# A change to a kernel

A Trainium2 kernel in Tile for eight cores. Each change is traced through the code before it is run; then its result is given, and at the end why.

## The inputs

From the reference program:

~~~python
kernel_name = 'mk_recurrent_d1_jaxref_r4_b42087'
~~~

The reference program's inputs, by name, type and shape, before any split over the cores:

~~~text
L0_attn_hidden_states: bfloat16 [4, 512, 1024]
L0_attn_Wq: bfloat16 [1024, 1024]
L0_attn_Wk: bfloat16 [1024, 1024]
L0_attn_Wv: bfloat16 [1024, 1024]
L0_attn_Wo: bfloat16 [1024, 1024]
L0_ffn_weight: bfloat16 [1024, 1024]
L0_ffn_bias: bfloat16 [1024]
L0_ffn_gate_w: bfloat16 [8, 1024]
L0_ffn_in_channel_scale: bfloat16 [8, 1024]
L0_ffn_out_channel_scale: bfloat16 [8, 1024]
~~~

## The kernel

This version passes the check below.

~~~python
import numpy as np
import ml_dtypes
import concourse.bass as bass
import concourse.tile as tile
from concourse import mybir
from concourse.libnrt import (
    PhysicalAddress,
    get_dma_mask_from_physical,
    logical_to_physical_core_id,
)
BF = mybir.dt.bfloat16
F32 = mybir.dt.float32
ACT = mybir.ActivationFunctionType
ALU = mybir.AluOpType
AX = mybir.AxisListType
POOL = mybir.EngineType.Pool
SP = mybir.EngineType.SP
def input_shard_spec():
    batch = ("core_a", "core_b")
    return {
        "L0_attn_hidden_states": (batch, None, None),
        "L0_attn_Wq": (None, "hbm"),
        "L0_attn_Wk": (None, "hbm"),
        "L0_attn_Wv": (None, "hbm"),
        "L0_attn_Wo": (None, "hbm"),
        "L0_ffn_weight": ("hbm", None),
        "L0_ffn_bias": ("hbm",),
        "L0_ffn_out_channel_scale": (None, "hbm"),
    }
def _tables():
    inv = 1.0 / 10000.0 ** (np.arange(0, 64, 2, dtype=np.float32) / 64)
    ang = np.arange(512, dtype=np.float32)[None, :] * inv[:, None].astype(np.float32)
    cs = np.stack([np.cos(ang), np.sin(ang)], axis=1)
    return np.tile(cs, (4, 1, 1)).astype(ml_dtypes.bfloat16)
def kernel(tc: tile.TileContext, ins: dict, outs: list) -> None:
    nc = tc.nc
    out = outs[0]
    x = ins["L0_attn_hidden_states"]
    cs_dram = nc.inline_tensor(_tables(), name="rot_tables")
    id_dram = nc.inline_tensor(np.eye(128, dtype=ml_dtypes.bfloat16), name="ident128")
    from contextlib import ExitStack
    with ExitStack() as st:
        cst = st.enter_context(tc.sbuf_pool(name="cst", bufs=1))
        wk = st.enter_context(tc.sbuf_pool(name="wk", bufs=2))
        pmm = st.enter_context(tc.psum_pool(name="pmm", bufs=2))
        ps_ = st.enter_context(tc.psum_pool(name="ps", bufs=4))
        pt_ = st.enter_context(tc.psum_pool(name="pt", bufs=2))
        peerT = [cst.tile([128, 4, 128], BF, name=f"peerT{q}") for q in range(4)]
        gath = [cst.tile([128, 8, 512], BF, name=f"gath{q}") for q in range(4)]
        x_sb = [cst.tile([128, 1024], BF, name=f"x{t}") for t in range(4)]
        Wv = cst.tile([128, 8, 512], BF, name="Wv")
        Wq = cst.tile([128, 8, 512], BF, name="Wq")
        Wk = cst.tile([128, 8, 512], BF, name="Wk")
        Wo_own = cst.tile([128, 4, 512], BF, name="Wo_own")
        Wo_peer = cst.tile([128, 4, 512], BF, name="Wo_peer")
        wt = [cst.tile([128, 1024], BF, name=f"wt{i}") for i in range(4)]
        gate = cst.tile([8, 1024], BF, name="gate")
        ics = cst.tile([8, 1024], BF, name="ics")
        ocs = cst.tile([8, 512], BF, name="ocs")
        bias_b = cst.tile([128, 512], BF, name="bias_b")
        cs = cst.tile([128, 2, 512], BF, name="cs")
        ident = cst.tile([128, 128], BF, name="ident")
        for t in range(4):
            nc.sync.dma_start(x_sb[t][:], x[0, t * 128:(t + 1) * 128, :])
        nc.scalar.dma_start(ident[:], id_dram[:, :])
        nc.scalar.dma_start(gate[:], ins["L0_ffn_gate_w"][:, :])
        def wview(w):
            return w[:, :].rearrange("(k p) c -> p k c", p=128)
        for hh in range(2):
            nc.sync.dma_start(Wv[:, hh * 4:hh * 4 + 4, :], wview(ins["L0_attn_Wv"])[:, hh * 4:hh * 4 + 4, :])
        nc.sync.dma_start(Wk[:], wview(ins["L0_attn_Wk"]))
        nc.scalar.dma_start(cs[:], cs_dram[:, :, :])
        nc.sync.dma_start(Wq[:], wview(ins["L0_attn_Wq"]))
        nc.scalar.dma_start(ics[:], ins["L0_ffn_in_channel_scale"][:, :])
        nc.scalar.dma_start(ocs[:], ins["L0_ffn_out_channel_scale"][:, :])
        nc.scalar.dma_start(bias_b[:], ins["L0_ffn_bias"][:].rearrange("(a c) -> a c", a=1).broadcast_to([128, 512]))
        for i in range(4):
            nc.sync.dma_start(wt[i][:], ins["L0_ffn_weight"][i * 128:(i + 1) * 128, :])
        pid = nc.sync.partition_id()
        half = nc.sync.snap(pid % 2)
        wo = ins["L0_attn_Wo"]
        nc.sync.dma_start(Wo_own[:], wo[bass.ds(half * 512, 512), :].rearrange("(k p) c -> p k c", p=128))
        nc.sync.dma_start(Wo_peer[:], wo[bass.ds(512 - half * 512, 512), :].rearrange("(k p) c -> p k c", p=128))
        shared = [t[:] for t in peerT] + [t[:] for t in gath]
        cc = st.enter_context(tc.collective(replica_groups=[list(range(8))], shared_outs=shared, sems=8))
        eps = cst.tile([128, 1], F32, name="eps")
        nc.vector.memset(eps[:], 1e-5)
        vaug = [cst.tile([128, 8, 65], BF, name=f"vaug{t}") for t in range(4)]
        for t in range(4):
            nc.gpsimd.memset(vaug[t][:, :, 64:65], 1.0)
        xnT = cst.tile([128, 8, 512], BF, name="xnT")
        for t in range(4):
            stt = wk.tile([128, 2, 6], F32, name="stt")
            for c in range(2):
                nc.vector.bn_stats(stt[:, c, :], x_sb[t][:, c * 512:(c + 1) * 512])
            mv = wk.tile([128, 2], F32, name="mv")
            nc.vector.bn_aggr(mv[:], stt[:])
            rs = wk.tile([128, 1], F32, name="rs")
            nc.scalar.activation(rs[:], mv[:, 1:2], ACT.Sqrt, bias=eps[:])
            nc.vector.reciprocal(rs[:], rs[:])
            xn = wk.tile([128, 1024], BF, name="xn")
            nc.vector.tensor_scalar(xn[:], x_sb[t][:], mv[:, 0:1], rs[:], op0=ALU.subtract, op1=ALU.mult)
            pst = ps_.tile([128, 8, 128], BF, name="s")
            for k in range(8):
                nc.tensor.transpose(pst[:, k, :], xn[:, k * 128:(k + 1) * 128], ident[:])
            if t % 2 == 0:
                nc.scalar.copy(xnT[:, :, t * 128:(t + 1) * 128], pst[:])
            else:
                nc.vector.tensor_copy(xnT[:, :, t * 128:(t + 1) * 128], pst[:])
        gT = cst.tile([128, 8, 8], BF, name="gT")
        pst = pt_.tile([128, 8, 8], BF, name="t")
        for k in range(8):
            nc.tensor.transpose(pst[:, k, :], gate[:, k * 128:(k + 1) * 128], ident[0:8, 0:8])
        nc.vector.tensor_copy(gT[:], pst[:])
        for t in range(4):
            mm = pmm.tile([128, 512], F32, name="mm")
            for k in range(8):
                nc.tensor.matmul(mm[:], lhsT=xnT[:, k, t * 128:(t + 1) * 128], rhs=Wv[:, k, :], start=(k == 0), stop=(k == 7))
            nc.scalar.copy(vaug[t][:, :, 0:64], mm[:].rearrange("p (h d) -> p h d", d=64))
        lg = pt_.tile([128, 4, 8], F32, name="t")
        for t in range(4):
            for k in range(8):
                nc.tensor.matmul(lg[:, t, :], lhsT=xnT[:, k, t * 128:(t + 1) * 128], rhs=gT[:, k, :], start=(k == 0), stop=(k == 7))
        mx = cst.tile([128, 4], F32, name="mx")
        nc.vector.tensor_reduce(mx[:], lg[:], axis=AX.X, op=ALU.max)
        ex = cst.tile([128, 4, 8], F32, name="ex")
        nc.vector.tensor_tensor(ex[:], lg[:], mx[:].unsqueeze(2).broadcast_to([128, 4, 8]), op=ALU.subtract)
        nc.scalar.activation(ex[:], ex[:], ACT.Exp)
        sm = cst.tile([128, 4], F32, name="sm")
        nc.vector.tensor_reduce(sm[:], ex[:], axis=AX.X, op=ALU.add)
        nc.vector.reciprocal(sm[:], sm[:])
        rt = cst.tile([128, 4, 8], BF, name="rt")
        nc.vector.tensor_tensor(rt[:], ex[:], sm[:].unsqueeze(2).broadcast_to([128, 4, 8]), op=ALU.mult)
        rT = cst.tile([8, 512], BF, name="rT")
        prt = pt_.tile([8, 512], BF, name="t")
        for t in range(4):
            nc.tensor.transpose(prt[:, t * 128:(t + 1) * 128], rt[:, t, :], ident[:])
        nc.vector.tensor_copy(rT[:], prt[:])
        rot = {}
        PT = {}
        def proj(nm, W, g):
            raw = wk.tile([128, 2, 512], BF, name="raw")
            for e in range(2):
                mm = pmm.tile([128, 512], F32, name="mm")
                for k in range(8):
                    nc.tensor.matmul(mm[:], lhsT=W[:, k, g * 256 + e:(g + 1) * 256:2], rhs=xnT[:, k, :], start=(k == 0), stop=(k == 7))
                nc.scalar.copy(raw[:, e, :], mm[:])
            t1 = wk.tile([128, 2, 512], BF, name="t1")
            t2 = wk.tile([128, 2, 512], BF, name="t2")
            nc.vector.tensor_tensor(t1[:], raw[:], cs[:, 0:1, :].broadcast_to([128, 2, 512]), op=ALU.mult)
            nc.vector.tensor_tensor(t2[:], raw[:], cs[:, 1:2, :].broadcast_to([128, 2, 512]), op=ALU.mult)
            r = cst.tile([128, 2, 512], BF, name=f"rot_{nm}{g}")
            for e in range(2):
                nc.vector.tensor_tensor(r[:, e, :], t1[:, e, :], t2[:, 1 - e, :], op=ALU.add)
            rot[nm, g] = r
        def scores(g):
            for kt in range(4):
                N = 512 - kt * 128
                P = cst.tile([128, 4, N], BF, name=f"P{g}{kt}")
                PT[g, kt] = P
                sp = [ps_.tile([128, 512], F32, name="s") for _ in range(4)]
                for e in range(2):
                    for h in range(4):
                        rows = slice(32 * h, 32 * h + 32)
                        nc.tensor.matmul(
                            sp[h][:, 0:N],
                            lhsT=rot["k", g][rows, e, kt * 128:(kt + 1) * 128],
                            rhs=rot["q", g][rows, e, kt * 128:512],
                            start=(e == 0), stop=(e == 1), tile_position=(32 * h, 0),
                        )
                for h in range(4):
                    nc.scalar.activation(P[:, h, :], sp[h][:, 0:N], ACT.Exp, scale=0.125)
                nc.gpsimd.affine_select(
                    P[:, :, 0:128], P[:, :, 0:128], pattern=[[0, 4], [1, 128]],
                    compare_op=ALU.is_ge, fill=0.0, base=0, channel_multiplier=-1,
                )
        for g in range(2):
            proj("k", Wk, g)
            proj("q", Wq, g)
            scores(g)
        wbT = cst.tile([128, 8, 512], BF, name="wbT")
        for i in range(4):
            pst = ps_.tile([128, 8, 128], BF, name="s")
            for k in range(8):
                nc.tensor.transpose(pst[:, k, :], wt[i][:, k * 128:(k + 1) * 128], ident[:])
            nc.scalar.activation(wbT[:, :, i * 128:(i + 1) * 128], pst[:], ACT.Sign)
        xs = cst.tile([128, 8, 512], BF, name="xs")
        for k in range(8):
            pi = ps_.tile([128, 512], F32, name="s")
            nc.tensor.matmul(pi[:], lhsT=ics[:, k * 128:(k + 1) * 128], rhs=rT[:], start=True, stop=True)
            nc.vector.tensor_tensor(xs[:, k, :], pi[:], xnT[:, k, :], op=ALU.mult)
        osc = cst.tile([128, 4, 512], BF, name="osc")
        for t in range(4):
            po = ps_.tile([128, 512], F32, name="s")
            nc.tensor.matmul(po[:], lhsT=rT[:, t * 128:(t + 1) * 128], rhs=ocs[:], start=True, stop=True)
            nc.scalar.copy(osc[:, t, :], po[:])
        zz = {}
        def ffn(t):
            mm = pmm.tile([128, 512], F32, name="mm")
            for k in range(8):
                nc.tensor.matmul(mm[:], lhsT=xs[:, k, t * 128:(t + 1) * 128], rhs=wbT[:, k, :], start=(k == 0), stop=(k == 7))
            u = wk.tile([128, 512], F32, name="u")
            nc.vector.tensor_tensor(u[:], mm[:], osc[:, t, :], op=ALU.mult)
            nc.vector.tensor_tensor(u[:], u[:], bias_b[:], op=ALU.add)
            th = wk.tile([128, 512], F32, name="th")
            nc.scalar.activation(th[:], u[:], ACT.Tanh, scale=0.5)
            z = cst.tile([128, 512], F32, name=f"z{t}")
            nc.vector.scalar_tensor_tensor(z[:], th[:], 1.0, u[:], op0=ALU.add, op1=ALU.mult)
            zz[t] = z
        attT = {}
        def av(t):
            at = wk.tile([128, 8, 64], BF, name="at")
            for g in range(2):
                pa = pt_.tile([128, 4, 65], F32, name="t")
                for h in range(4):
                    for kt in range(t + 1):
                        o = (t - kt) * 128
                        nc.tensor.matmul(pa[:, h, :], lhsT=PT[g, kt][:, h, o:o + 128], rhs=vaug[kt][:, g * 4 + h, :], start=(kt == 0), stop=(kt == t))
                rc = wk.tile([128, 4, 1], F32, name="rc")
                nc.vector.reciprocal(rc[:], pa[:, :, 64:65])
                nc.vector.tensor_tensor(at[:, g * 4:(g + 1) * 4, :], pa[:, :, 0:64], rc[:].broadcast_to([128, 4, 64]), op=ALU.mult)
            aT = cst.tile([128, 4, 128], BF, name=f"aT{t}")
            pst = pt_.tile([128, 4, 128], BF, name="t")
            flat = at[:].rearrange("p h d -> p (h d)")
            for i in range(4):
                nc.tensor.transpose(pst[:, i, :], flat[:, i * 128:(i + 1) * 128], ident[:])
            nc.scalar.copy(aT[:], pst[:])
            attT[t] = aT
            for arm in tc.SwitchCoreId([POOL], n=256):
                n4 = arm.node_id_4
                me = arm.pa.phys
                ph = logical_to_physical_core_id(arm.logical ^ 1, n4)
                tgt = PhysicalAddress.from_phys(ph, node_id=n4)
                mask = get_dma_mask_from_physical(me, ph)
                assert mask == 0xFFFF
                cc.remote_dma(
                    peerT[t][:], aT[:], remote_sem=cc.sems[t],
                    pid=tgt.pnc, routing_id=tgt.rid, dma_engine_mask=mask,
                )
            cc.wait_inc(cc.sems[t], 16, acquire=[peerT[t][:]])
        def oproj(t):
            mm = pmm.tile([128, 512], F32, name="mm")
            for i in range(4):
                nc.tensor.matmul(mm[:], lhsT=attT[t][:, i, :], rhs=Wo_own[:, i, :], start=(i == 0), stop=False)
            for i in range(4):
                nc.tensor.matmul(mm[:], lhsT=peerT[t][:, i, :], rhs=Wo_peer[:, i, :], start=False, stop=(i == 3))
            y = wk.tile([128, 512], F32, name="y")
            nc.vector.scalar_tensor_tensor(y[:], mm[:], 0.5, zz[t][:], op0=ALU.mult, op1=ALU.mult)
            res = cst.tile([128, 512], BF, name=f"res{t}")
            off = nc.vector.snap(nc.vector.partition_id() % 2 * 512) if t == 0 else halfoff[0]
            halfoff[0] = off
            nc.vector.tensor_tensor(res[:], y[:], x_sb[t][:, bass.ds(off, 512)], op=ALU.add)
            for arm in tc.SwitchCoreId([POOL, SP], n=256):
                lg_ = arm.logical
                rank = lg_ % 8
                n4 = arm.node_id_4
                base = lg_ - rank
                me = arm.pa.phys
                ph = logical_to_physical_core_id(base, n4)
                tgt = PhysicalAddress.from_phys(ph, node_id=n4)
                cc.remote_dma(
                    gath[t][:, rank, :], res[:], remote_sem=cc.sems[4 + t],
                    pid=tgt.pnc, routing_id=tgt.rid,
                    dma_engine_mask=get_dma_mask_from_physical(me, ph),
                )
                if rank == 0:
                    total = sum(
                        bin(get_dma_mask_from_physical(logical_to_physical_core_id(base + r, n4), ph)).count("1")
                        for r in range(8)
                    )
                    cc.wait_inc(cc.sems[4 + t], total, acquire=[gath[t][:]])
                    nc.sync.dma_start(
                        out[:, t * 128:(t + 1) * 128, :].rearrange("b p c -> p b c"),
                        gath[t][:].rearrange("p (b h) c -> p b (h c)", b=4),
                    )
        halfoff = [None]
        av(0)
        ffn(0)
        av(1)
        oproj(0)
        ffn(1)
        av(2)
        oproj(1)
        ffn(2)
        av(3)
        oproj(2)
        ffn(3)
        oproj(3)
~~~

## The check

Each version is built for the chip and then run in the instruction-level simulator with its race detector on. The run must end, and the outputs must be finite and agree with the reference within bounds. A version can fail by a data race, a semaphore race, a deadlock, NaN or inf, wrong values, a read of memory that it has not written, or a refusal by the build. The simulator fills memory that was never written with NaN and refuses most reads of bytes that still belong to an earlier tile. Tile gives a tile its slot at its first write; tiles of one tag take their slots in the order in which the code first writes them, while other ready work may be reordered; a deadlock over slots is found when the kernel is built.

## Change 1, to the kernel above

~~~diff
--- before.py
+++ after.py
@@ -1,3 +1,4 @@
+from contextlib import ExitStack
 import numpy as np
 import ml_dtypes
 import concourse.bass as bass
@@ -38,7 +39,6 @@
     x = ins["L0_attn_hidden_states"]
     cs_dram = nc.inline_tensor(_tables(), name="rot_tables")
     id_dram = nc.inline_tensor(np.eye(128, dtype=ml_dtypes.bfloat16), name="ident128")
-    from contextlib import ExitStack
     with ExitStack() as st:
         cst = st.enter_context(tc.sbuf_pool(name="cst", bufs=1))
         wk = st.enter_context(tc.sbuf_pool(name="wk", bufs=2))
@@ -46,7 +46,8 @@
         ps_ = st.enter_context(tc.psum_pool(name="ps", bufs=4))
         pt_ = st.enter_context(tc.psum_pool(name="pt", bufs=2))
         peerT = [cst.tile([128, 4, 128], BF, name=f"peerT{q}") for q in range(4)]
-        gath = [cst.tile([128, 8, 512], BF, name=f"gath{q}") for q in range(4)]
+        pieces = [(0, 0, 512), (1, 0, 512), (2, 0, 512), (3, 0, 256), (3, 256, 256)]
+        gath = [cst.tile([128, 8, n], BF, name=f"gath{i}") for i, (_, _, n) in enumerate(pieces)]
         x_sb = [cst.tile([128, 1024], BF, name=f"x{t}") for t in range(4)]
         Wv = cst.tile([128, 8, 512], BF, name="Wv")
         Wq = cst.tile([128, 8, 512], BF, name="Wq")
@@ -55,145 +56,177 @@
         Wo_peer = cst.tile([128, 4, 512], BF, name="Wo_peer")
         wt = [cst.tile([128, 1024], BF, name=f"wt{i}") for i in range(4)]
         gate = cst.tile([8, 1024], BF, name="gate")
-        ics = cst.tile([8, 1024], BF, name="ics")
-        ocs = cst.tile([8, 512], BF, name="ocs")
+        ics4 = cst.tile([128, 1024], BF, name="ics4")
+        ocs4 = cst.tile([128, 512], BF, name="ocs4")
         bias_b = cst.tile([128, 512], BF, name="bias_b")
         cs = cst.tile([128, 2, 512], BF, name="cs")
         ident = cst.tile([128, 128], BF, name="ident")
+        warm = cst.tile([128, 1], F32, name="warm")
+        nc.vector.memset(warm[:], 0.0)
+        mhalf = cst.tile([128, 1], F32, name="mhalf")
+        nc.vector.memset(mhalf[:], -0.5)
+        nc.scalar.activation(warm[:], warm[:], ACT.Exp)
+        def wview(w):
+            return w[:, :].rearrange("(k p) c -> p k c", p=128)
         for t in range(4):
             nc.sync.dma_start(x_sb[t][:], x[0, t * 128:(t + 1) * 128, :])
         nc.scalar.dma_start(ident[:], id_dram[:, :])
         nc.scalar.dma_start(gate[:], ins["L0_ffn_gate_w"][:, :])
-        def wview(w):
-            return w[:, :].rearrange("(k p) c -> p k c", p=128)
         for hh in range(2):
             nc.sync.dma_start(Wv[:, hh * 4:hh * 4 + 4, :], wview(ins["L0_attn_Wv"])[:, hh * 4:hh * 4 + 4, :])
         nc.sync.dma_start(Wk[:], wview(ins["L0_attn_Wk"]))
-        nc.scalar.dma_start(cs[:], cs_dram[:, :, :])
+        nc.sync.dma_start(cs[:], cs_dram[:, :, :])
         nc.sync.dma_start(Wq[:], wview(ins["L0_attn_Wq"]))
-        nc.scalar.dma_start(ics[:], ins["L0_ffn_in_channel_scale"][:, :])
-        nc.scalar.dma_start(ocs[:], ins["L0_ffn_out_channel_scale"][:, :])
-        nc.scalar.dma_start(bias_b[:], ins["L0_ffn_bias"][:].rearrange("(a c) -> a c", a=1).broadcast_to([128, 512]))
         for i in range(4):
             nc.sync.dma_start(wt[i][:], ins["L0_ffn_weight"][i * 128:(i + 1) * 128, :])
+        for r in range(4):
+            nc.sync.dma_start(ics4[32 * r:32 * r + 8, :], ins["L0_ffn_in_channel_scale"][:, :])
+            nc.sync.dma_start(ocs4[32 * r:32 * r + 8, :], ins["L0_ffn_out_channel_scale"][:, :])
+        nc.sync.dma_start(bias_b[:], ins["L0_ffn_bias"][:].rearrange("(a c) -> a c", a=1).broadcast_to([128, 512]))
         pid = nc.sync.partition_id()
         half = nc.sync.snap(pid % 2)
         wo = ins["L0_attn_Wo"]
         nc.sync.dma_start(Wo_own[:], wo[bass.ds(half * 512, 512), :].rearrange("(k p) c -> p k c", p=128))
         nc.sync.dma_start(Wo_peer[:], wo[bass.ds(512 - half * 512, 512), :].rearrange("(k p) c -> p k c", p=128))
         shared = [t[:] for t in peerT] + [t[:] for t in gath]
-        cc = st.enter_context(tc.collective(replica_groups=[list(range(8))], shared_outs=shared, sems=8))
-        eps = cst.tile([128, 1], F32, name="eps")
-        nc.vector.memset(eps[:], 1e-5)
+        cc = st.enter_context(tc.collective(replica_groups=[list(range(8))], shared_outs=shared, sems=9))
         vaug = [cst.tile([128, 8, 65], BF, name=f"vaug{t}") for t in range(4)]
         for t in range(4):
             nc.gpsimd.memset(vaug[t][:, :, 64:65], 1.0)
+        rtp = cst.tile([128, 4, 4, 32], BF, name="rtp")
+        nc.gpsimd.memset(rtp[:], 0.0)
+        st.enter_context(tc.manual_schedule(engines={mybir.EngineType.PE}))
         xnT = cst.tile([128, 8, 512], BF, name="xnT")
-        for t in range(4):
-            stt = wk.tile([128, 2, 6], F32, name="stt")
-            for c in range(2):
-                nc.vector.bn_stats(stt[:, c, :], x_sb[t][:, c * 512:(c + 1) * 512])
+        xns = {}
+        def norm(t):
             mv = wk.tile([128, 2], F32, name="mv")
-            nc.vector.bn_aggr(mv[:], stt[:])
             rs = wk.tile([128, 1], F32, name="rs")
-            nc.scalar.activation(rs[:], mv[:, 1:2], ACT.Sqrt, bias=eps[:])
-            nc.vector.reciprocal(rs[:], rs[:])
+            if t == 1:
+                junk = wk.tile([128, 1024], BF, name="junk", bufs=1)
+                sm_ = wk.tile([128, 2], F32, name="sm_", bufs=1)
+                nm_ = wk.tile([128, 1], F32, name="nm_", bufs=1)
+                nc.scalar.activation(junk[:], x_sb[t][:], ACT.Copy, accum_out=sm_[:, 0:1])
+                nc.scalar.mul(nm_[:], sm_[:, 0:1], -1.0 / 1024)
+                nc.scalar.activation(junk[:], x_sb[t][:], ACT.Square, bias=nm_[:], accum_out=sm_[:, 1:2])
+                nc.vector.tensor_scalar(mv[:], sm_[:], 1.0 / 1024, None, op0=ALU.mult)
+            else:
+                stt = wk.tile([128, 2, 6], F32, name="stt")
+                for c in range(2):
+                    nc.vector.bn_stats(stt[:, c, :], x_sb[t][:, c * 512:(c + 1) * 512])
+                nc.vector.bn_aggr(mv[:], stt[:])
+            nc.gpsimd.tensor_scalar(mv[:, 1:2], mv[:, 1:2], 1e-5, None, op0=ALU.add)
+            nc.gpsimd.tensor_tensor(rs[:], mv[:, 1:2], mhalf[:], op=ALU.pow)
             xn = wk.tile([128, 1024], BF, name="xn")
             nc.vector.tensor_scalar(xn[:], x_sb[t][:], mv[:, 0:1], rs[:], op0=ALU.subtract, op1=ALU.mult)
+            xns[t] = xn
+        def trans(t):
             pst = ps_.tile([128, 8, 128], BF, name="s")
             for k in range(8):
-                nc.tensor.transpose(pst[:, k, :], xn[:, k * 128:(k + 1) * 128], ident[:])
-            if t % 2 == 0:
+                nc.tensor.transpose(pst[:, k, :], xns[t][:, k * 128:(k + 1) * 128], ident[:])
+            if t < 3:
                 nc.scalar.copy(xnT[:, :, t * 128:(t + 1) * 128], pst[:])
             else:
                 nc.vector.tensor_copy(xnT[:, :, t * 128:(t + 1) * 128], pst[:])
         gT = cst.tile([128, 8, 8], BF, name="gT")
-        pst = pt_.tile([128, 8, 8], BF, name="t")
-        for k in range(8):
-            nc.tensor.transpose(pst[:, k, :], gate[:, k * 128:(k + 1) * 128], ident[0:8, 0:8])
-        nc.vector.tensor_copy(gT[:], pst[:])
-        for t in range(4):
+        def gate_trans():
+            pst = pt_.tile([128, 8, 8], BF, name="t")
+            for k in range(8):
+                nc.tensor.transpose(pst[:, k, :], gate[:, k * 128:(k + 1) * 128], ident[0:8, 0:8])
+            nc.scalar.copy(gT[:], pst[:])
+        def vproj(t, eng):
             mm = pmm.tile([128, 512], F32, name="mm")
             for k in range(8):
                 nc.tensor.matmul(mm[:], lhsT=xnT[:, k, t * 128:(t + 1) * 128], rhs=Wv[:, k, :], start=(k == 0), stop=(k == 7))
-            nc.scalar.copy(vaug[t][:, :, 0:64], mm[:].rearrange("p (h d) -> p h d", d=64))
-        lg = pt_.tile([128, 4, 8], F32, name="t")
-        for t in range(4):
-            for k in range(8):
-                nc.tensor.matmul(lg[:, t, :], lhsT=xnT[:, k, t * 128:(t + 1) * 128], rhs=gT[:, k, :], start=(k == 0), stop=(k == 7))
-        mx = cst.tile([128, 4], F32, name="mx")
-        nc.vector.tensor_reduce(mx[:], lg[:], axis=AX.X, op=ALU.max)
-        ex = cst.tile([128, 4, 8], F32, name="ex")
-        nc.vector.tensor_tensor(ex[:], lg[:], mx[:].unsqueeze(2).broadcast_to([128, 4, 8]), op=ALU.subtract)
-        nc.scalar.activation(ex[:], ex[:], ACT.Exp)
-        sm = cst.tile([128, 4], F32, name="sm")
-        nc.vector.tensor_reduce(sm[:], ex[:], axis=AX.X, op=ALU.add)
-        nc.vector.reciprocal(sm[:], sm[:])
-        rt = cst.tile([128, 4, 8], BF, name="rt")
-        nc.vector.tensor_tensor(rt[:], ex[:], sm[:].unsqueeze(2).broadcast_to([128, 4, 8]), op=ALU.mult)
-        rT = cst.tile([8, 512], BF, name="rT")
-        prt = pt_.tile([8, 512], BF, name="t")
-        for t in range(4):
-            nc.tensor.transpose(prt[:, t * 128:(t + 1) * 128], rt[:, t, :], ident[:])
-        nc.vector.tensor_copy(rT[:], prt[:])
+            src = mm[:].rearrange("p (h d) -> p h d", d=64)
+            if eng == "act":
+                nc.scalar.copy(vaug[t][:, :, 0:64], src)
+            else:
+                nc.vector.tensor_copy(vaug[t][:, :, 0:64], src)
+        rT4 = cst.tile([128, 512], BF, name="rT4")
+        def router_logits():
+            lg = pt_.tile([128, 4, 8], F32, name="t")
+            for t in range(4):
+                for k in range(8):
+                    nc.tensor.matmul(lg[:, t, :], lhsT=xnT[:, k, t * 128:(t + 1) * 128], rhs=gT[:, k, :], start=(k == 0), stop=(k == 7))
+            mx = cst.tile([128, 4], F32, name="mx")
+            nc.vector.tensor_reduce(mx[:], lg[:], axis=AX.X, op=ALU.max)
+            ex = cst.tile([128, 4, 8], F32, name="ex")
+            nc.vector.tensor_tensor(ex[:], lg[:], mx[:].unsqueeze(2).broadcast_to([128, 4, 8]), op=ALU.subtract)
+            nc.scalar.activation(ex[:], ex[:], ACT.Exp)
+            sm = cst.tile([128, 4], F32, name="sm")
+            nc.vector.tensor_reduce(sm[:], ex[:], axis=AX.X, op=ALU.add)
+            nc.vector.reciprocal(sm[:], sm[:])
+            nc.vector.tensor_tensor(ex[:], ex[:], sm[:].unsqueeze(2).broadcast_to([128, 4, 8]), op=ALU.mult)
+            nc.gpsimd.tensor_copy(rtp[:, :, :, 0:8], ex[:].unsqueeze(2).broadcast_to([128, 4, 4, 8]))
+        def router_trans():
+            prt = pt_.tile([128, 512], BF, name="t")
+            for t in range(4):
+                nc.tensor.transpose(prt[:, t * 128:(t + 1) * 128], rtp[:, t, :, :].rearrange("p r e -> p (r e)"), ident[:])
+            nc.vector.tensor_copy(rT4[:], prt[:])
         rot = {}
         PT = {}
-        def proj(nm, W, g):
-            raw = wk.tile([128, 2, 512], BF, name="raw")
+        raws = {}
+        def proj(nm, W, g, e):
+            if e == 0:
+                raws[nm, g] = wk.tile([128, 2, 512], BF, name="raw")
+            raw = raws[nm, g]
+            mm = pmm.tile([128, 512], F32, name="mm")
+            for k in range(8):
+                nc.tensor.matmul(mm[:], lhsT=W[:, k, g * 256 + e:(g + 1) * 256:2], rhs=xnT[:, k, :], start=(k == 0), stop=(k == 7))
+            nc.scalar.copy(raw[:, e, :], mm[:])
+            if e == 1:
+                t1 = wk.tile([128, 2, 512], BF, name="t1")
+                t2 = wk.tile([128, 2, 512], BF, name="t2")
+                nc.vector.tensor_tensor(t1[:], raw[:], cs[:, 0:1, :].broadcast_to([128, 2, 512]), op=ALU.mult)
+                nc.vector.tensor_tensor(t2[:], raw[:], cs[:, 1:2, :].broadcast_to([128, 2, 512]), op=ALU.mult)
+                r = cst.tile([128, 2, 512], BF, name=f"rot_{nm}{g}")
+                for e_ in range(2):
+                    nc.vector.tensor_tensor(r[:, e_, :], t1[:, e_, :], t2[:, 1 - e_, :], op=ALU.add)
+                rot[nm, g] = r
+        def scores(g, kt):
+            N = 512 - kt * 128
+            P = cst.tile([128, 4, N], BF, name=f"P{g}{kt}")
+            PT[g, kt] = P
+            sp = [ps_.tile([128, 512], F32, name="s") for _ in range(4)]
             for e in range(2):
-                mm = pmm.tile([128, 512], F32, name="mm")
-                for k in range(8):
-                    nc.tensor.matmul(mm[:], lhsT=W[:, k, g * 256 + e:(g + 1) * 256:2], rhs=xnT[:, k, :], start=(k == 0), stop=(k == 7))
-                nc.scalar.copy(raw[:, e, :], mm[:])
-            t1 = wk.tile([128, 2, 512], BF, name="t1")
-            t2 = wk.tile([128, 2, 512], BF, name="t2")
-            nc.vector.tensor_tensor(t1[:], raw[:], cs[:, 0:1, :].broadcast_to([128, 2, 512]), op=ALU.mult)
-            nc.vector.tensor_tensor(t2[:], raw[:], cs[:, 1:2, :].broadcast_to([128, 2, 512]), op=ALU.mult)
-            r = cst.tile([128, 2, 512], BF, name=f"rot_{nm}{g}")
-            for e in range(2):
-                nc.vector.tensor_tensor(r[:, e, :], t1[:, e, :], t2[:, 1 - e, :], op=ALU.add)
-            rot[nm, g] = r
-        def scores(g):
-            for kt in range(4):
-                N = 512 - kt * 128
-                P = cst.tile([128, 4, N], BF, name=f"P{g}{kt}")
-                PT[g, kt] = P
-                sp = [ps_.tile([128, 512], F32, name="s") for _ in range(4)]
-                for e in range(2):
-                    for h in range(4):
-                        rows = slice(32 * h, 32 * h + 32)
-                        nc.tensor.matmul(
-                            sp[h][:, 0:N],
-                            lhsT=rot["k", g][rows, e, kt * 128:(kt + 1) * 128],
-                            rhs=rot["q", g][rows, e, kt * 128:512],
-                            start=(e == 0), stop=(e == 1), tile_position=(32 * h, 0),
-                        )
                 for h in range(4):
-                    nc.scalar.activation(P[:, h, :], sp[h][:, 0:N], ACT.Exp, scale=0.125)
-                nc.gpsimd.affine_select(
-                    P[:, :, 0:128], P[:, :, 0:128], pattern=[[0, 4], [1, 128]],
-                    compare_op=ALU.is_ge, fill=0.0, base=0, channel_multiplier=-1,
-                )
-        for g in range(2):
-            proj("k", Wk, g)
-            proj("q", Wq, g)
-            scores(g)
+                    rows = slice(32 * h, 32 * h + 32)
+                    nc.tensor.matmul(
+                        sp[h][:, 0:N],
+                        lhsT=rot["k", g][rows, e, kt * 128:(kt + 1) * 128],
+                        rhs=rot["q", g][rows, e, kt * 128:512],
+                        start=(e == 0), stop=(e == 1), tile_position=(32 * h, 0),
+                    )
+            for h in range(4):
+                nc.scalar.activation(P[:, h, :], sp[h][:, 0:N], ACT.Exp, scale=0.125)
+            nc.gpsimd.affine_select(
+                P[:, :, 0:128], P[:, :, 0:128], pattern=[[0, 4], [1, 128]],
+                compare_op=ALU.is_ge, fill=0.0, base=0, channel_multiplier=-1,
+            )
         wbT = cst.tile([128, 8, 512], BF, name="wbT")
-        for i in range(4):
+        def wtrans(i):
             pst = ps_.tile([128, 8, 128], BF, name="s")
             for k in range(8):
                 nc.tensor.transpose(pst[:, k, :], wt[i][:, k * 128:(k + 1) * 128], ident[:])
             nc.scalar.activation(wbT[:, :, i * 128:(i + 1) * 128], pst[:], ACT.Sign)
         xs = cst.tile([128, 8, 512], BF, name="xs")
-        for k in range(8):
-            pi = ps_.tile([128, 512], F32, name="s")
-            nc.tensor.matmul(pi[:], lhsT=ics[:, k * 128:(k + 1) * 128], rhs=rT[:], start=True, stop=True)
-            nc.vector.tensor_tensor(xs[:, k, :], pi[:], xnT[:, k, :], op=ALU.mult)
+        def in_scale(q):
+            pi = [ps_.tile([128, 512], F32, name="s") for _ in range(4)]
+            for r in range(4):
+                k = q * 4 + r
+                rows = slice(32 * r, 32 * r + 8)
+                nc.tensor.matmul(pi[r][:], lhsT=ics4[rows, k * 128:(k + 1) * 128], rhs=rT4[rows, :], start=True, stop=True, tile_position=(32 * r, 0))
+            for r in range(4):
+                k = q * 4 + r
+                nc.vector.tensor_tensor(xs[:, k, :], pi[r][:], xnT[:, k, :], op=ALU.mult)
         osc = cst.tile([128, 4, 512], BF, name="osc")
-        for t in range(4):
-            po = ps_.tile([128, 512], F32, name="s")
-            nc.tensor.matmul(po[:], lhsT=rT[:, t * 128:(t + 1) * 128], rhs=ocs[:], start=True, stop=True)
-            nc.scalar.copy(osc[:, t, :], po[:])
+        def out_scale():
+            po = [ps_.tile([128, 512], F32, name="s") for _ in range(4)]
+            for t in range(4):
+                rows = slice(32 * t, 32 * t + 8)
+                nc.tensor.matmul(po[t][:], lhsT=rT4[rows, t * 128:(t + 1) * 128], rhs=ocs4[rows, :], start=True, stop=True, tile_position=(32 * t, 0))
+            for t in range(4):
+                nc.scalar.copy(osc[:, t, :], po[t][:])
         zz = {}
         def ffn(t):
             mm = pmm.tile([128, 512], F32, name="mm")
@@ -207,25 +240,28 @@
             z = cst.tile([128, 512], F32, name=f"z{t}")
             nc.vector.scalar_tensor_tensor(z[:], th[:], 1.0, u[:], op0=ALU.add, op1=ALU.mult)
             zz[t] = z
-        attT = {}
-        def av(t):
-            at = wk.tile([128, 8, 64], BF, name="at")
-            for g in range(2):
-                pa = pt_.tile([128, 4, 65], F32, name="t")
-                for h in range(4):
-                    for kt in range(t + 1):
-                        o = (t - kt) * 128
-                        nc.tensor.matmul(pa[:, h, :], lhsT=PT[g, kt][:, h, o:o + 128], rhs=vaug[kt][:, g * 4 + h, :], start=(kt == 0), stop=(kt == t))
-                rc = wk.tile([128, 4, 1], F32, name="rc")
-                nc.vector.reciprocal(rc[:], pa[:, :, 64:65])
-                nc.vector.tensor_tensor(at[:, g * 4:(g + 1) * 4, :], pa[:, :, 0:64], rc[:].broadcast_to([128, 4, 64]), op=ALU.mult)
-            aT = cst.tile([128, 4, 128], BF, name=f"aT{t}")
+        ats = {}
+        aT = [cst.tile([128, 4, 128], BF, name=f"aT{t}") for t in range(4)]
+        rc = cst.tile([128, 4, 8, 1], F32, name="rc")
+        def av(t, g):
+            if t not in ats:
+                ats[t] = cst.tile([128, 8, 64], BF, name=f"at{t}")
+            at = ats[t]
+            pa = pt_.tile([128, 4, 65], F32, name="t")
+            for h in range(4):
+                for kt in range(t + 1):
+                    o = (t - kt) * 128
+                    nc.tensor.matmul(pa[:, h, :], lhsT=PT[g, kt][:, h, o:o + 128], rhs=vaug[kt][:, g * 4 + h, :], start=(kt == 0), stop=(kt == t))
+            r = rc[:, t, g * 4:g * 4 + 4, :]
+            nc.vector.reciprocal(r, pa[:, :, 64:65])
+            nc.vector.tensor_tensor(at[:, g * 4:(g + 1) * 4, :], pa[:, :, 0:64], r.broadcast_to([128, 4, 64]), op=ALU.mult)
+        def at_trans(t):
             pst = pt_.tile([128, 4, 128], BF, name="t")
-            flat = at[:].rearrange("p h d -> p (h d)")
+            flat = ats[t][:].rearrange("p h d -> p (h d)")
             for i in range(4):
                 nc.tensor.transpose(pst[:, i, :], flat[:, i * 128:(i + 1) * 128], ident[:])
-            nc.scalar.copy(aT[:], pst[:])
-            attT[t] = aT
+            nc.scalar.copy(aT[t][:], pst[:])
+        def swap(t):
             for arm in tc.SwitchCoreId([POOL], n=256):
                 n4 = arm.node_id_4
                 me = arm.pa.phys
@@ -234,22 +270,24 @@
                 mask = get_dma_mask_from_physical(me, ph)
                 assert mask == 0xFFFF
                 cc.remote_dma(
-                    peerT[t][:], aT[:], remote_sem=cc.sems[t],
+                    peerT[t][:], aT[t][:], remote_sem=cc.sems[t],
                     pid=tgt.pnc, routing_id=tgt.rid, dma_engine_mask=mask,
                 )
             cc.wait_inc(cc.sems[t], 16, acquire=[peerT[t][:]])
-        def oproj(t):
+        off = nc.vector.snap(nc.vector.partition_id() % 2 * 512)
+        res = [cst.tile([128, n], BF, name=f"res{i}") for i, (_, _, n) in enumerate(pieces)]
+        def oproj(i):
+            t, c0, n = pieces[i]
             mm = pmm.tile([128, 512], F32, name="mm")
-            for i in range(4):
-                nc.tensor.matmul(mm[:], lhsT=attT[t][:, i, :], rhs=Wo_own[:, i, :], start=(i == 0), stop=False)
-            for i in range(4):
-                nc.tensor.matmul(mm[:], lhsT=peerT[t][:, i, :], rhs=Wo_peer[:, i, :], start=False, stop=(i == 3))
+            for k in range(4):
+                nc.tensor.matmul(mm[:, 0:n], lhsT=aT[t][:, k, :], rhs=Wo_own[:, k, c0:c0 + n], start=(k == 0), stop=False)
+            for k in range(4):
+                nc.tensor.matmul(mm[:, 0:n], lhsT=peerT[t][:, k, :], rhs=Wo_peer[:, k, c0:c0 + n], start=False, stop=(k == 3))
             y = wk.tile([128, 512], F32, name="y")
-            nc.vector.scalar_tensor_tensor(y[:], mm[:], 0.5, zz[t][:], op0=ALU.mult, op1=ALU.mult)
-            res = cst.tile([128, 512], BF, name=f"res{t}")
-            off = nc.vector.snap(nc.vector.partition_id() % 2 * 512) if t == 0 else halfoff[0]
-            halfoff[0] = off
-            nc.vector.tensor_tensor(res[:], y[:], x_sb[t][:, bass.ds(off, 512)], op=ALU.add)
+            nc.vector.scalar_tensor_tensor(y[:, 0:n], mm[:, 0:n], 0.5, zz[t][:, c0:c0 + n], op0=ALU.mult, op1=ALU.mult)
+            nc.vector.tensor_tensor(res[i][:], y[:, 0:n], x_sb[t][:, bass.ds(off + c0, n)], op=ALU.add)
+        def send(i):
+            t, c0, n = pieces[i]
             for arm in tc.SwitchCoreId([POOL, SP], n=256):
                 lg_ = arm.logical
                 rank = lg_ % 8
@@ -259,7 +297,7 @@
                 ph = logical_to_physical_core_id(base, n4)
                 tgt = PhysicalAddress.from_phys(ph, node_id=n4)
                 cc.remote_dma(
-                    gath[t][:, rank, :], res[:], remote_sem=cc.sems[4 + t],
+                    gath[i][:, rank, :], res[i][:], remote_sem=cc.sems[4 + i],
                     pid=tgt.pnc, routing_id=tgt.rid,
                     dma_engine_mask=get_dma_mask_from_physical(me, ph),
                 )
@@ -268,21 +306,72 @@
                         bin(get_dma_mask_from_physical(logical_to_physical_core_id(base + r, n4), ph)).count("1")
                         for r in range(8)
                     )
-                    cc.wait_inc(cc.sems[4 + t], total, acquire=[gath[t][:]])
-                    nc.sync.dma_start(
-                        out[:, t * 128:(t + 1) * 128, :].rearrange("b p c -> p b c"),
-                        gath[t][:].rearrange("p (b h) c -> p b (h c)", b=4),
-                    )
-        halfoff = [None]
-        av(0)
+                    cc.wait_inc(cc.sems[4 + i], total, acquire=[gath[i][:]])
+                    if n == 512:
+                        nc.sync.dma_start(
+                            out[:, t * 128:(t + 1) * 128, :].rearrange("b p c -> p b c"),
+                            gath[i][:].rearrange("p (b h) c -> p b (h c)", b=4),
+                        )
+                    else:
+                        for h in range(2):
+                            nc.sync.dma_start(
+                                out[:, t * 128:(t + 1) * 128, h * 512 + c0:h * 512 + c0 + n].rearrange("b p c -> p b c"),
+                                gath[i][:, h:8:2, :],
+                            )
+        for t in range(4):
+            norm(t)
+        trans(0)
+        gate_trans()
+        trans(1)
+        vproj(0, "act")
+        trans(2)
+        vproj(1, "act")
+        trans(3)
+        router_logits()
+        proj("k", Wk, 0, 0)
+        proj("k", Wk, 0, 1)
+        router_trans()
+        proj("q", Wq, 0, 0)
+        proj("q", Wq, 0, 1)
+        wtrans(0)
+        wtrans(1)
+        in_scale(0)
+        proj("k", Wk, 1, 0)
+        scores(0, 0)
+        proj("k", Wk, 1, 1)
+        scores(0, 1)
+        proj("q", Wq, 1, 0)
+        scores(0, 2)
+        proj("q", Wq, 1, 1)
+        scores(0, 3)
+        vproj(2, "dve")
+        wtrans(2)
+        wtrans(3)
+        scores(1, 0)
+        vproj(3, "dve")
+        in_scale(1)
+        av(0, 0)
+        scores(1, 1)
+        av(1, 0)
+        av(2, 0)
+        out_scale()
         ffn(0)
-        av(1)
-        oproj(0)
+        scores(1, 2)
+        av(3, 0)
+        av(0, 1)
         ffn(1)
-        av(2)
-        oproj(1)
+        scores(1, 3)
+        at_trans(0)
+        av(1, 1)
+        at_trans(1)
+        av(2, 1)
+        at_trans(2)
         ffn(2)
-        av(3)
-        oproj(2)
+        av(3, 1)
+        at_trans(3)
+        for t in range(4):
+            swap(t)
         ffn(3)
-        oproj(3)
+        for i in range(5):
+            oproj(i)
+            send(i)
~~~

### Trace

1. Hunks in order.
   - `gath` is cut into five pieces; piece 3 becomes two tiles of 256 columns.
   - `ics4` and `ocs4` hold four copies at partitions 0, 32, 64 and 96.
   - `warm` and `mhalf` are new, and loads move to the SP queue.
   - `sems=9`; `rtp` is new; PE is put under `manual_schedule`.
   - `norm` uses a Pool power, and t=1 takes its statistics on ACT.
   - `trans`, `gate_trans`, `vproj`, `router_*`, `proj`, `scores`, `wtrans`, `in_scale`, `out_scale` and `av` become functions.
   - `at` and `rc` move to `cst`. `swap` and `send` are split from `av` and `oproj`.
   - The call order at the end is new.

2. Space, in bytes per partition with 32-byte padding.
   - `peerT` 4096, `gath` 3*8192+2*4096 = 32768, x 8192, three W 24576, two Wo 8192 and `wt` 8192 give 86016.
   - `gate` 2048, `ics4` 2048, `ocs4` 1024, bias 1024, `cs` 2048, `ident` 256, `warm` and `mhalf` 64 give 94528.
   - `vaug` 4*1056 = 4224, `rtp` 1024, `xnT` 8192, `gT` 128, `mx`/`ex`/`sm` 192, `rT4` 1024, `rot` 8192 and P 20480 give 137984.
   - `wbT` 8192, `xs` 8192, `osc` 4096, z 8192, `at` 4096, `aT` 4096, `rc` 128 and `res` 4096 give 179072.
   - `wk`: seven 2 KiB tags twice (xn, raw, t1, t2, u, th, y) is 28672, stt/mv/rs 256, junk 2048, and `sm_`/`nm_` 64, which is 31040.
   - The total is 210112. The Trainium skill's SBUF page gives about 208 KiB usable, so about 2,700 remain. It fits, if narrowly. PSUM is 2+4+2 = 8 banks, unchanged.

3. `norm`. Can four calls before `trans(0)` block on two `xn` slots? xn2 needs xn0's reader, `trans(0)`, which needs only xn0, `ident` and a free "s" bank. xn3 needs `trans(1)`, which follows `gate_trans` on PE; that reads `gate` and `ident`, both from DMAs. Nothing there waits for norm(2) or norm(3). `mv` and `rs` turn over as each `tensor_scalar` finishes on DVE. No cycle exists.

4. `norm` values. For t=1, `sm_[:, 0:1]` is the sum, `nm_` is minus the mean, and Square with that bias accumulates the sum of squared deviations. `nc.vector.tensor_scalar(mv[:], sm_[:], 1.0 / 1024, ...)` yields mean and variance in the columns that `bn_aggr` fills for the others. `accum_out` is F32, and only the discarded `junk` is bf16. Pool adds 1e-5 and raises to `mhalf` = -0.5, replacing square root and reciprocal. All Pool operands are SBUF, so the ban on PSUM for Pool is kept. The Trainium skill does not say whether Pool's power is legal; this is a residual risk.

5. `rtp` and `rT4`. `rtp` is zeroed whole, then `rtp[:, :, :, 0:8]` receives `ex` broadcast over four copies; both are on Pool, and Tile tracks the overlap. For token block t the transpose input is [128, 128] with column r*32+e. The output row 32r+e therefore holds expert e. Rows 32r to 32r+7 of `rT4` carry the gate values. The old `rt` was also bf16, so rounding is alike.

6. `in_scale`. Are unwritten rows of `ics4` read? The DMAs fill `ics4[32 * r:32 * r + 8, :]`, and the matmul uses `rows = slice(32 * r, 32 * r + 8)`, so rows 8 to 31 of each quadrant stay untouched. For q=1, r=3: k=7, columns 896:1024, rows 96:104, `tile_position=(96, 0)`, matching the start partition. Row tiles may not share a bank at once; `pi` is four distinct tiles in four banks, so they do not. `out_scale` does the same with t in place of r, taking columns t*128 of `rT4` and writing `po[t]`. Both operands begin at the same partition.

7. Slots under the fixed PE order.
   - Tag "s": trans 0 to 3, wtrans 0 and 1, in_scale(0) with 4, scores(0,0) with 4, and so on. Each is read by an ACT or DVE instruction that needs no later PE work: scores by Exp, wtrans by Sign, in_scale by a multiply with a complete `xnT`. `in_scale(0)` needs `rT4`, whose `router_trans` stands earlier.
   - Tag "t": gate, lg, prt, then pa(0,0), pa(1,0), pa(2,0), pa(3,0), pa(0,1), at_trans(0), pa(1,1) and so on. pa's readers write `ats[t]` in `cst`, so they hold no rotating SBUF slot.
   - Tag "mm": vproj, proj, vproj(2), vproj(3), ffn, oproj, each drained by one copy or multiply.
   - Tag "raw": k0, q0, k1, q1. k1's first write awaits k0's t1 and t2, and both halves of k0 precede it on PE.
   The cycle being sought does not appear.

8. Is every producer ahead of its reader on PE? `scores(0, 0)` follows both halves of k0 and q0. `scores(1, 0)` follows q1's second half. `av(2, 0)` reads `vaug[2]`, from `vproj(2)`; `av(3, 0)` reads `vaug[3]`, from `vproj(3)`, and P00 to P03. `av(2, 1)` reads P10, P11 and P12, with scores(1,2) earlier; `av(3, 1)` follows scores(1,3). `ffn(0)` needs both in_scale calls, four wtrans and out_scale; all precede. `at_trans(0)` follows `av(0, 1)`.

9. Accumulation groups in one bank: `lg` and `pa` run each group from start to stop before the next opens, so a later clear of `has_written` leaves finished data intact. `oproj` runs its eight matmuls unbroken, over `mm[:, 0:n]`.

10. Swaps. Each core sends `aT[t]`, then waits 16 on `cc.sems[t]`, for t = 0 to 3. The partner does the same without needing any later event. `aT` has a tile per t and is never rewritten. `acquire=[peerT[t][:]]` orders the arrival ahead of `oproj`'s read. The last three swaps no longer sit behind rank 0's output wait.

11. Sends. i runs 0 to 4, `cc.sems[4 + i]` reaches index 8, and there are 9. Each semaphore takes one send from each of eight cores, and rank 0 waits for the sum of the mask bits. Could rank 0's wait on piece 0 stop the others? Their piece 0 needs only swaps already finished or independent of rank 0's sends. Hence no hang.

12. Output of pieces 3 and 4. Rank is 2b+h, so `gath[i][:, h:8:2, :]` selects b = 0..3 as [128, 4, 256]; the destination columns h*512+c0 give the same shape. The four stores cover 0:256, 512:768, 256:512 and 768:1024. The residual slice `off + c0` ends at most at 512+256+256 = 1024. `y[:, 0:n]` is written before it is read.

13. `warm` is set by DVE before the Exp. `mhalf` is written before use. `vproj(…, "dve")` reads one PSUM input and writes columns 0 to 63 of `vaug`.

14. Weighing: no fault was found. The riskiest new access is the eight-row matmul on partly loaded `ics4`, closed by `rows = slice(32 * r, 32 * r + 8)`. Next come the roughly 2,700 spare bytes, the Pool power and the unseen rules of `manual_schedule`. The forecast is that the version should pass.

Verdict before the run: it passes the check (chance of passing: 80 in 100).

### Result

The version passed the check.

## Why change 1 passed

A near version read memory that it had not written, or went out of bounds:

~~~text
concourse.bass_interp.WorkerFailure: Worker process crashed during simulation: 1 (exit code 1), 2 (exit code 1), 3 (exit code 1), 4 (exit code 1), 5 (exit code 1), 6 (exit code 1), 7 (exit code 1), 8 (exit code 1)
Worker 1 raised RuntimeError: Attempt to read data for sbuf tensor osc_190 (id: 46) accessed memory that's uninitialized
(The other workers' errors are in this exception's `raised`, and on stderr.)
~~~

From that version to this one:

~~~diff
--- before.py
+++ after.py
@@ -355,9 +355,9 @@
         av(1, 0)
         av(2, 0)
+        out_scale()
         ffn(0)
         scores(1, 2)
         av(3, 0)
         av(0, 1)
-        out_scale()
         ffn(1)
         scores(1, 3)
~~~

One place where this change can break is the new call order. `ffn(t)` was already a function and still reads `osc[:, t, :]`; only the new function `out_scale()` writes `osc`, through `nc.scalar.copy(osc[:, t, :], po[t][:])`. Dependencies follow the order in which the code is traced, so a reader placed ahead of its writer gets no wait on it; it reads whatever the slot holds.

The passing version calls `out_scale()` directly before `ffn(0)`, so all four copies are recorded before the first `nc.vector.tensor_tensor(u[:], mm[:], osc[:, t, :], op=ALU.mult)`.

The near version differs only by that call, moved below `ffn(0)`, `scores(1, 2)`, `av(3, 0)` and `av(0, 1)`. Its message names `osc_190` as uninitialized: `ffn(0)` reads `osc[:, 0, :]` before any write to it. The message does not name the reading instruction, but `ffn(0)` is the only reader of `osc` ahead of the moved call. The rule comes from the code's order and the message. In the kernel before the change, the loop filling `osc` stood above every `ffn` call, which protected the read.

The trace in hindsight. The forecast was right. Step 8 decided it: it lists out_scale among what `ffn(0)` needs and finds that "all precede"; the near version breaks exactly that. Step 14 ranks other accesses as riskier and does not name `osc`.

False in step 1: `proj`, `scores` and `av` do not become functions; they already were, and each gains a parameter. False in step 10: a core does not stop to wait after each send, since `cc.wait_inc` by default only declares the coming count and holds no engine; what waits is the later access to the acquired buffer, here `oproj`'s read of `peerT[t]`. Its last sentence is false too: in the old order the swap of t=1 preceded `oproj(0)`, so only the last two swaps came after a send, and `cc.wait_inc` held neither. In step 11 likewise it is rank 0's store, reading `gath[i]`, that waits; the finding of no hang stands. Step 2 recounts to 210112 and about 2,700 spare, and step 9 holds.

The result settles the doubts left open in steps 4 and 14 for this check: the Pool power, the space and `manual_schedule` were accepted by build and simulator. The chip was not run.

To carry over. When inline blocks become functions called in a new order, check for each tile that the call writing it stands before the first call reading it, since a read traced earlier gets no wait on the later write.
